# Attention scores as 32-row strip matmuls, with matching key masks, score bank layout and head-pair order

A Trainium2 kernel in raw Bass, reviewed for correctness before it was run.

## The reference

~~~python
import numpy as np
import jax
import jax.numpy as jnp
def _softmax(x, axis=-1):
    return jax.nn.softmax(x, axis=axis)
def _gelu(x):
    return jax.nn.gelu(x, approximate=True)
def _silu(x):
    return jax.nn.silu(x)
def _sigmoid(x):
    return jax.nn.sigmoid(x)
def _layernorm(x, axis=-1, eps=1e-05):
    m = jnp.mean(x, axis=axis, keepdims=True)
    v = jnp.var(x, axis=axis, keepdims=True)
    return (x - m) / jnp.sqrt(v + eps)
def _scatter_add(tgt, idx, src, axis=0):
    return tgt.at[idx].add(src)
def _segment_sum(src, seg, n):
    return jax.ops.segment_sum(src, seg, n)
kernel_name = 'mk_xattn_seq_d2_seqx_r8_344056'
def setup_inputs(seed: int=0):
    np.random.seed(seed)
    _w = jnp.asarray
    def _rec_inputs():
        import jax
        import jax.numpy as jnp
        _rk = jax.random.key(seed)
        x = 7.22e-05 + 1 * jax.random.normal(jax.random.fold_in(_rk, 1), (32, 64, 256), jnp.float32)
        _lenS = 64 - jax.random.randint(jax.random.fold_in(_rk, 7), (32,), 0, max(1, 64 // 4) + 1, jnp.int32)
        _lenS2 = 64 - jax.random.randint(jax.random.fold_in(_rk, 8), (32,), 0, max(1, 64 // 4) + 1, jnp.int32)
        _ctx_1024P = jax.random.normal(jax.random.fold_in(_rk, 11), (32, 16, 128), jnp.float32)
        _ctx_1024c = jax.random.dirichlet(jax.random.fold_in(_rk, 511), 0.3 * jnp.ones((16,), jnp.float32), (32, 64))
        _ctx_1024t = jnp.einsum('bsk,bkd->bsd', _ctx_1024c, _ctx_1024P)
        _ctx_1024t = _ctx_1024t * jax.lax.rsqrt(jnp.mean(jnp.square(_ctx_1024t)) + 1e-12) * 0.953939
        ctx_1024 = -0.000514642 + 1.00011 * (_ctx_1024t + 0.3 * jax.random.normal(jax.random.fold_in(_rk, 611), (32, 64, 128), jnp.float32))
        pos_1xS = jnp.broadcast_to(jnp.arange(64, dtype=jnp.int32), (1, 64))
        _validS = jnp.arange(64)[None, :] < _lenS[:, None]
        _validS2 = jnp.arange(64)[None, :] < _lenS2[:, None]
        _causal = jnp.tril(jnp.ones((64, 64), dtype=bool))
        mask_BxS_ik0 = jnp.where(jnp.broadcast_to(_validS[:, :], (32, 64)), 0, 1).astype(jnp.int32)
        return (x, ctx_1024, pos_1xS, mask_BxS_ik0)
    x, ctx_1024, pos_1xS, mask_BxS_ik0 = _rec_inputs()
    def _L0_xattn_setup():
        import jax, jax.numpy as jnp
        import numpy as np
        H = 256
        NH = 16
        HD = H // NH
        CH = 128
        CC = 128
        CHD = CC // NH
        I = 688
        B = 2
        L = 256
        LE = 128
        EPS = 1e-06
        def rms_norm(x, w):
            xf = x.astype(jnp.float32)
            var = jnp.mean(xf * xf, axis=-1, keepdims=True)
            return (w * (xf * jax.lax.rsqrt(var + EPS))).astype(x.dtype)
        def expert_mask(tt):
            vm = jnp.zeros(tt.shape, dtype=bool)
            vm = vm.at[:, :-1].set((tt[:, :-1] == 1) & (tt[:, 1:] == 1))
            return vm
        def rotate_half(x):
            d = x.shape[-1] // 2
            return jnp.concatenate([-x[..., d:], x[..., :d]], axis=-1)
        def apply_rotary(q, k, position_ids, seq_len):
            inv = 1.0 / 10000.0 ** (jnp.arange(0, HD, 2, dtype=jnp.float32) / HD)
            t = jnp.arange(seq_len, dtype=jnp.float32)
            freqs = jnp.outer(t, inv)
            emb = jnp.concatenate([freqs, freqs], axis=-1)
            cos = jnp.cos(emb)[position_ids][:, None].astype(q.dtype)
            sin = jnp.sin(emb)[position_ids][:, None].astype(q.dtype)
            return (q * cos + rotate_half(q) * sin, k * cos + rotate_half(k) * sin)
        def sdpa(q, k, v, causal):
            scale = 1.0 / np.sqrt(q.shape[-1])
            scores = jnp.einsum('bhqd,bhkd->bhqk', q * scale, k)
            if causal:
                mask = jnp.tril(jnp.ones((q.shape[-2], k.shape[-2]), dtype=bool))
                scores = jnp.where(mask, scores, jnp.finfo(jnp.float32).min)
            p = jax.nn.softmax(scores.astype(jnp.float32), axis=-1).astype(q.dtype)
            return jnp.einsum('bhqk,bhkd->bhqd', p, v)
        def heads(x, nh, hd):
            b, l, _ = x.shape
            return x.reshape(b, l, nh, hd).transpose(0, 2, 1, 3)
        key = jax.random.key(seed)
        ks = jax.random.split(key, 20)
        s = 0.02
        f32 = jnp.float32
        return {'hidden_states': jax.random.normal(ks[0], (B, L, H), f32), 'encoder_outputs': jax.random.normal(ks[1], (B, LE, CH), f32), 'token_type_ids': jax.random.randint(ks[2], (B, L), 0, 2, jnp.int32), 'position_ids': jnp.arange(L, dtype=jnp.int32)[None, :], 'ln_in_w': jnp.ones((H,), f32), 'ln_post_attn_w': jnp.ones((H,), f32), 'ln_post_cross_w': jnp.ones((H,), f32), 'v_qkv': jax.random.normal(ks[3], (H, 3 * H), f32) * s, 'l_qkv': jax.random.normal(ks[4], (H, 3 * H), f32) * s, 'v_dense': jax.random.normal(ks[5], (H, H), f32) * s, 'l_dense': jax.random.normal(ks[6], (H, H), f32) * s, 'cq_w': jax.random.normal(ks[7], (H, CC), f32) * s, 'ckv_w': jax.random.normal(ks[8], (CH, 2 * CC), f32) * s, 'cdense_w': jax.random.normal(ks[9], (CC, H), f32) * s, 'v_gate': jax.random.normal(ks[10], (H, I), f32) * s, 'v_up': jax.random.normal(ks[11], (H, I), f32) * s, 'v_down': jax.random.normal(ks[12], (I, H), f32) * s, 'l_gate': jax.random.normal(ks[13], (H, I), f32) * s, 'l_up': jax.random.normal(ks[14], (H, I), f32) * s, 'l_down': jax.random.normal(ks[15], (I, H), f32) * s}
    _L0_xattn_all = _L0_xattn_setup()
    _L0_xattn_in = {k: v for k, v in _L0_xattn_all.items() if k in ('ln_in_w', 'ln_post_attn_w', 'ln_post_cross_w', 'v_qkv', 'l_qkv', 'v_dense', 'l_dense', 'cq_w', 'ckv_w', 'cdense_w', 'v_gate', 'v_up', 'v_down', 'l_gate', 'l_up', 'l_down')}
    del _L0_xattn_all
    def _L1_xattn_setup():
        import jax, jax.numpy as jnp
        import numpy as np
        EPS = 1e-06
        def _rmsnorm(x, w):
            var = jnp.mean(jnp.square(x), axis=-1, keepdims=True)
            return x * jax.lax.rsqrt(var + EPS) * w
        key = jax.random.key(seed)
        ks = jax.random.split(key, 6)
        B, N, M = (4, 512, 256)
        d_model, memory_dim = (256, 128)
        hidden_states = jax.random.normal(ks[0], (B, N, d_model), dtype=jnp.float32)
        memory = jax.random.normal(ks[1], (B, M, memory_dim), dtype=jnp.float32)
        W_mem = jax.random.normal(ks[2], (d_model, memory_dim), dtype=jnp.float32) / np.sqrt(memory_dim)
        W_gate = jax.random.normal(ks[3], (d_model, 2 * d_model), dtype=jnp.float32) / np.sqrt(2 * d_model)
        b_gate = jax.random.normal(ks[4], (d_model,), dtype=jnp.float32) * 0.01
        norm_w = jnp.ones((d_model,), dtype=jnp.float32)
        return {'hidden_states': hidden_states, 'memory': memory, 'W_mem': W_mem, 'W_gate': W_gate, 'b_gate': b_gate, 'norm_w': norm_w}
    _L1_xattn_all = _L1_xattn_setup()
    _L1_xattn_in = {k: v for k, v in _L1_xattn_all.items() if k in ('W_mem', 'W_gate', 'b_gate', 'norm_w')}
    del _L1_xattn_all
    return {'x': x, 'ctx_1024': ctx_1024, 'pos_1xS': pos_1xS, 'mask_BxS_ik0': mask_BxS_ik0, 'L0_xattn_ln_in_w': _L0_xattn_in['ln_in_w'], 'L0_xattn_ln_post_attn_w': _L0_xattn_in['ln_post_attn_w'], 'L0_xattn_ln_post_cross_w': _L0_xattn_in['ln_post_cross_w'], 'L0_xattn_v_qkv': _L0_xattn_in['v_qkv'], 'L0_xattn_l_qkv': _L0_xattn_in['l_qkv'], 'L0_xattn_v_dense': _L0_xattn_in['v_dense'], 'L0_xattn_l_dense': _L0_xattn_in['l_dense'], 'L0_xattn_cq_w': _L0_xattn_in['cq_w'], 'L0_xattn_ckv_w': _L0_xattn_in['ckv_w'], 'L0_xattn_cdense_w': _L0_xattn_in['cdense_w'], 'L0_xattn_v_gate': _L0_xattn_in['v_gate'], 'L0_xattn_v_up': _L0_xattn_in['v_up'], 'L0_xattn_v_down': _L0_xattn_in['v_down'], 'L0_xattn_l_gate': _L0_xattn_in['l_gate'], 'L0_xattn_l_up': _L0_xattn_in['l_up'], 'L0_xattn_l_down': _L0_xattn_in['l_down'], 'L1_xattn_W_mem': _L1_xattn_in['W_mem'], 'L1_xattn_W_gate': _L1_xattn_in['W_gate'], 'L1_xattn_b_gate': _L1_xattn_in['b_gate'], 'L1_xattn_norm_w': _L1_xattn_in['norm_w']}
def reference(x, ctx_1024, pos_1xS, mask_BxS_ik0, L0_xattn_ln_in_w, L0_xattn_ln_post_attn_w, L0_xattn_ln_post_cross_w, L0_xattn_v_qkv, L0_xattn_l_qkv, L0_xattn_v_dense, L0_xattn_l_dense, L0_xattn_cq_w, L0_xattn_ckv_w, L0_xattn_cdense_w, L0_xattn_v_gate, L0_xattn_v_up, L0_xattn_v_down, L0_xattn_l_gate, L0_xattn_l_up, L0_xattn_l_down, L1_xattn_W_mem, L1_xattn_W_gate, L1_xattn_b_gate, L1_xattn_norm_w):
    import jax
    import jax.numpy as jnp
    def _L0_xattn_ref(hidden_states, encoder_outputs, token_type_ids, position_ids, ln_in_w, ln_post_attn_w, ln_post_cross_w, v_qkv, l_qkv, v_dense, l_dense, cq_w, ckv_w, cdense_w, v_gate, v_up, v_down, l_gate, l_up, l_down):
        import jax, jax.numpy as jnp
        import numpy as np
        H = 256
        NH = 16
        HD = H // NH
        CH = 128
        CC = 128
        CHD = CC // NH
        I = 688
        B = 2
        L = 256
        LE = 128
        EPS = 1e-06
        def rms_norm(x, w):
            xf = x.astype(jnp.float32)
            var = jnp.mean(xf * xf, axis=-1, keepdims=True)
            return (w * (xf * jax.lax.rsqrt(var + EPS))).astype(x.dtype)
        def expert_mask(tt):
            vm = jnp.zeros(tt.shape, dtype=bool)
            vm = vm.at[:, :-1].set((tt[:, :-1] == 1) & (tt[:, 1:] == 1))
            return vm
        def rotate_half(x):
            d = x.shape[-1] // 2
            return jnp.concatenate([-x[..., d:], x[..., :d]], axis=-1)
        def apply_rotary(q, k, position_ids, seq_len):
            inv = 1.0 / 10000.0 ** (jnp.arange(0, HD, 2, dtype=jnp.float32) / HD)
            t = jnp.arange(seq_len, dtype=jnp.float32)
            freqs = jnp.outer(t, inv)
            emb = jnp.concatenate([freqs, freqs], axis=-1)
            cos = jnp.cos(emb)[position_ids][:, None].astype(q.dtype)
            sin = jnp.sin(emb)[position_ids][:, None].astype(q.dtype)
            return (q * cos + rotate_half(q) * sin, k * cos + rotate_half(k) * sin)
        def sdpa(q, k, v, causal):
            scale = 1.0 / np.sqrt(q.shape[-1])
            scores = jnp.einsum('bhqd,bhkd->bhqk', q * scale, k)
            if causal:
                mask = jnp.tril(jnp.ones((q.shape[-2], k.shape[-2]), dtype=bool))
                scores = jnp.where(mask, scores, jnp.finfo(jnp.float32).min)
            p = jax.nn.softmax(scores.astype(jnp.float32), axis=-1).astype(q.dtype)
            return jnp.einsum('bhqk,bhkd->bhqd', p, v)
        def heads(x, nh, hd):
            b, l, _ = x.shape
            return x.reshape(b, l, nh, hd).transpose(0, 2, 1, 3)
        b, l, _ = hidden_states.shape
        vm = expert_mask(token_type_ids)[..., None]
        residual = hidden_states
        x = rms_norm(hidden_states, ln_in_w)
        mixed = jnp.where(vm, x @ v_qkv, x @ l_qkv)
        q, k, v = jnp.split(mixed, 3, axis=-1)
        q, k, v = (heads(q, NH, HD), heads(k, NH, HD), heads(v, NH, HD))
        q, k = apply_rotary(q, k, position_ids, l)
        ctx = sdpa(q, k, v, causal=True)
        ctx = ctx.transpose(0, 2, 1, 3).reshape(b, l, H)
        attn_out = jnp.where(vm, ctx @ v_dense, ctx @ l_dense)
        hidden_states = residual + attn_out
        ci = rms_norm(hidden_states, ln_post_cross_w)
        cq = heads(ci @ cq_w, NH, CHD)
        ckv = encoder_outputs @ ckv_w
        ck, cv = jnp.split(ckv, 2, axis=-1)
        ck, cv = (heads(ck, NH, CHD), heads(cv, NH, CHD))
        cctx = sdpa(cq, ck, cv, causal=False)
        cctx = cctx.transpose(0, 2, 1, 3).reshape(b, l, CC)
        hidden_states = hidden_states + cctx @ cdense_w
        mi = rms_norm(hidden_states, ln_post_attn_w)
        v_out = jax.nn.silu(mi @ v_gate) * (mi @ v_up) @ v_down
        l_out = jax.nn.silu(mi @ l_gate) * (mi @ l_up) @ l_down
        hidden_states = hidden_states + jnp.where(vm, v_out, l_out)
        return hidden_states
    def _L1_xattn_ref(hidden_states, memory, W_mem, W_gate, b_gate, norm_w):
        import jax, jax.numpy as jnp
        import numpy as np
        EPS = 1e-06
        def _rmsnorm(x, w):
            var = jnp.mean(jnp.square(x), axis=-1, keepdims=True)
            return x * jax.lax.rsqrt(var + EPS) * w
        D = hidden_states.shape[-1]
        memory_proj = jnp.einsum('bme,de->bmd', memory, W_mem)
        scores = jnp.einsum('bnd,bmd->bnm', hidden_states, memory_proj) / jnp.sqrt(jnp.float32(D))
        attn = jax.nn.softmax(scores, axis=-1)
        memory_context = jnp.einsum('bnm,bmd->bnd', attn, memory_proj)
        gate_input = jnp.concatenate([hidden_states, memory_context], axis=-1)
        gate = jax.nn.sigmoid(jnp.einsum('bnf,df->bnd', gate_input, W_gate) + b_gate)
        fused = hidden_states + gate * memory_context
        return _rmsnorm(fused, norm_w)
    x = _L0_xattn_ref(x, ctx_1024, mask_BxS_ik0, pos_1xS, L0_xattn_ln_in_w, L0_xattn_ln_post_attn_w, L0_xattn_ln_post_cross_w, L0_xattn_v_qkv, L0_xattn_l_qkv, L0_xattn_v_dense, L0_xattn_l_dense, L0_xattn_cq_w, L0_xattn_ckv_w, L0_xattn_cdense_w, L0_xattn_v_gate, L0_xattn_v_up, L0_xattn_v_down, L0_xattn_l_gate, L0_xattn_l_up, L0_xattn_l_down)
    x = _L1_xattn_ref(x, ctx_1024, L1_xattn_W_mem, L1_xattn_W_gate, L1_xattn_b_gate, L1_xattn_norm_w)
    return x
_drawn_inputs = setup_inputs
def setup_inputs(seed=0):
    import zlib
    import numpy as np
    out = dict(_drawn_inputs(seed))
    spreads = {'L0_xattn_ln_in_w': (1.0, 0.6),
     'L0_xattn_ln_post_attn_w': (1.0, 0.6),
     'L0_xattn_ln_post_cross_w': (1.0, 0.6),
     'L1_xattn_norm_w': (1.0, 0.2)}
    factors = {'L0_xattn_v_qkv': 8.0,
     'L0_xattn_v_dense': 8.0,
     'L0_xattn_cq_w': 55.379,
     'L0_xattn_v_gate': 5.726,
     'L0_xattn_v_up': 5.625,
     'L0_xattn_v_down': 5.718,
     'L1_xattn_b_gate': 52.029}
    for name, (base, spread) in spreads.items():
        noise = np.random.default_rng([zlib.crc32(name.encode()), seed]).standard_normal(out[name].shape)
        drawn = base * np.exp(spread * noise) if base else spread * noise
        out[name] = jnp.asarray(drawn.astype(out[name].dtype))
    for name, factor in factors.items():
        out[name] = (out[name] * factor).astype(out[name].dtype)
    return out
~~~

## The kernel before

This version passed the check below.

Parts that the change does not touch are left out, as marked.

~~~python
from contextlib import ExitStack
import numpy as np
import concourse.bass as bass
from concourse import mybir
F32 = mybir.dt.float32
F32R = mybir.dt.float32r
BF16 = mybir.dt.bfloat16
I32 = mybir.dt.int32
ALU = mybir.AluOpType
ACT = mybir.ActivationFunctionType
AX = mybir.AxisListType
P = 128
BATCH, SEQ, H = 32, 64, 256
NH, HD = 16, 16
CC, CHD = 128, 8
INTER = 688
N_TOK = BATCH * SEQ
TILES = 2
GT = TILES * P
GROUPS = N_TOK // GT
HC = H // P
REST = P // 2
JWS = [min(P, INTER - REST - j0) for j0 in range(0, INTER - REST, P)] + [REST]
NJ = len(JWS)
J0 = np.cumsum([0] + JWS).tolist()
PAIRS = NH // 2
EPS = 1e-6
NEG = -1.0e30
C_ID, C_H16, C_H8, C_CAUS, C_BLK, C_ROPE, C_IOTA, C_NEXT, C_END = np.cumsum(
    [0, P, 4, 8, SEQ, P, 2 * HD, 1, 1]).tolist()
def shape_constants():
    c = np.zeros((P, C_END), np.float32)
    row = np.arange(P)
    c[:, C_ID:C_ID + P] = np.eye(P)
    c[:, C_H16:C_H16 + 4] = (row[:, None] % 64) // HD == np.arange(4)
    c[:, C_H8:C_H8 + 8] = (row[:, None] % 64) // CHD == np.arange(8)
    c[:, C_CAUS:C_CAUS + SEQ] = np.where(np.arange(SEQ) <= row[:, None] % SEQ, 0, NEG)
    c[:, C_BLK:C_BLK + P] = np.where(row[:, None] // SEQ == row // SEQ, 0, NEG)
    inv = (np.float32(1.0) / np.float32(10000.0) ** (np.arange(0, HD, 2, dtype=np.float32) / np.float32(HD)))
    freq = np.outer(np.arange(SEQ, dtype=np.float32), inv.astype(np.float32)).astype(np.float32)
    sin = np.sin(freq)
    c[:SEQ, C_ROPE:C_ROPE + HD] = np.tile(np.cos(freq), (1, 2))
    c[:SEQ, C_ROPE + HD:C_ROPE + 2 * HD] = np.concatenate([-sin, sin], 1)
    c[:, C_IOTA] = row
    c[:, C_NEXT] = row % SEQ < SEQ - 1
    return c
def xattn_kernel(nc, d, out):
    ctx = ExitStack()
    with ctx:
        def sb(name, shape, dt=F32):
            return ctx.enter_context(nc.sbuf_tensor(name, shape, dt))
        def sem(name):
            return ctx.enter_context(nc.semaphore(name))
        w_qkv = [sb(f"w_qkv_{s}", [P, 2, HC, 3 * H], F32R) for s in ("hi", "lo")]
        w_gu = [sb(f"w_gu_{s}", [P, 2, HC, 2 * INTER], F32R) for s in ("hi", "lo")]
        w_down = [sb(f"w_down_{s}", [P, NJ, 2, H], F32R) for s in ("hi", "lo")]
        w_dense = [sb(f"w_dense_{s}", [P, HC, 2, H], F32R) for s in ("hi", "lo")]
        w_cq = sb("w_cq", [P, HC, CC])
        w_ckv = sb("w_ckv", [P, 2 * CC])
        w_cdense = sb("w_cdense", [P, H])
        w_mem = sb("w_mem", [P, HC, CC])
        w_memT = sb("w_memT", [P, 2 * H])
        w_gate = sb("w_gate", [P, HC, H])
        b_gate = sb("b_gate", [P, H])
        w_norm = sb("w_norm", [P, H])
        ln = sb("ln", [P, 3, HC])
        cst = sb("cst", [P, C_END])
        ident = cst[:, C_ID:C_ID + P]
        ident_h = sb("ident_h", [P, P], BF16)
        causal_h = sb("causal_h", [P, 8, SEQ], BF16)
        block_h = sb("block_h", [P, P], BF16)
        rope = sb("rope", [P, 2 * HD])
# ... lines 73 to 88 left out
        E = [sb(f"E{t}", [P, NH * SEQ]) for t in range(TILES)]
# ... lines 90 to 103 left out
        with nc.sbuf_tensor("raw", [P, 4, 3 * H], F32) as raw:
# ... lines 105 to 116 left out
        mwT = [sb(f"mwT{t}", [P, P]) for t in range(TILES)]
        mm = sb("mm", [P, TILES, 4])
        z = [sb(f"z{t}", [P, H]) for t in range(TILES)]
        pos_i = h3[0][0:SEQ, 0:P].bitcast(I32)
        type_parts = [(kT[0][:, 0:GT], 0, GT)] + [(buf[:, :], (k + 1) * GT, (k + 2) * GT) for k, buf in enumerate((z[0], z[1], h2[0], h2[1], h3[1]))]
        type_parts.append((h3m[0][:, :], 6 * GT, 8 * GT))
        w_gate2 = h3m[1][:, :].rearrange("p (c n) -> p c n", c=HC)
        pos_f = [h3[0][0:SEQ, P:2 * P], mwT[0][0:SEQ, :], mwT[1][0:SEQ, :]]
        xyz = [ctx.enter_context(nc.psum_tensor(f"xyz{t}", [P, 3, 512], F32)) for t in range(TILES)]
        xy = [xyz[t][:, 0:2, :] for t in range(TILES)]
        yz = [xyz[t][:, 1:3, :].rearrange("p b (a w) -> p (b a) w", w=P) for t in range(TILES)]
        X = [xy[t][:, 0, :] for t in range(TILES)]
        Y = [xy[t][:, 1, :] for t in range(TILES)]
        Z = [xyz[t][:, 2, :] for t in range(TILES)]
        B = [ctx.enter_context(nc.psum_tensor(f"b_ps{t}", [P, 512], F32)) for t in range(TILES)]
        C = [B[1], B[0]]
        names = """ld_cst ld_pos ld_types ld_type0 type0_step last_ready route0_ready ld_ln ld_wa ld_wb ld_x ld_xT ld_ca ld_cb ld_bias ld_norm
            wsplit_hi wsplit_lo cst_ready pos_step hot_ready rope_ps rope_ready zeroed type_step route_ready ld_types_t
            route_t_step route_t_ready small_ready cq_ready
            xh_ready xl_ready xv_hi xv_lo xs_hi xs_lo ssx r1v r1 roper
            qk_ps v_ps rope_a rope_b qkz_a_ready qkz_b_ready vb_ready q_ps k_ps qT_ready kc_ready kTa_ready kT_ready s_ps max_ready sub_ready exp_ready
            pT_psx pT_psy pT_readyx pT_ready pv_ps rec_ready att_ready attT_ps attT_hi attT_lo dense_ps h1a h1_ready ss1 r2v r2
            h1T_ps h1T_ready cq_ps ckv_ps cq_ev ck_ev cvb_ready cQ_ps cK_ps cqT_ready ckc_ready ckTa_ready ckT_ready cs_ps cmax csub cexp
            cpT_psx cpT_psy cpT_readyx cpT_ready cpv_ps crec catt_ready cattT_ps cattT_ready cdense_ps h2_ready ss2 r3v r3 mi_ready
            miT_ps mh_ready ml_ready mv_hi mv_lo ms_hi ms_lo gu_ps th_ready up_ready gt_ready hid_ready hid_hi hid_lo down_ps h3a h3_ready h3T_ps h3T_ready
            hw_ps hw_ready g1_ready g1b_ready mpg_ready fold_ps fold_ready ms_ps mmax mexp mrec mhalf mwT_ps mwT_ready gate_ps
            zb_ready tz_ready gm_ready fused_ready ss4 r4v r4 out_ready""".split()
        S = {n: sem(n) for n in names}
        def tl(n, t):
            return 2 * n + t + 1
        def add_turned(eng, t, b, done):
            rows = slice(b * SEQ, (b + 1) * SEQ)
            eng.tensor_tensor(qkz[t][rows, :, b * SEQ:(b + 1) * SEQ],
                              E[t][rows, 0:2 * H].rearrange("p (g c) -> p g c", g=8),
                              E[t][rows, 2 * H:4 * H].rearrange("p (g c) -> p g c", g=8), ALU.add).then_inc(done, 1)
        def expand(eng, t, groups, g0, g1, done):
            heads = NH // groups
            mask = cst[:, C_H16:C_H16 + 4] if heads == 4 else cst[:, C_H8:C_H8 + 8]
            shape = [P, g1 - g0, heads, SEQ]
            eng.tensor_tensor(kT[t][:, g0 * heads * SEQ:g1 * heads * SEQ].rearrange("p (g h k) -> p g h k", g=g1 - g0, h=heads),
                              kc[t][:, g0 * SEQ:g1 * SEQ].rearrange("p (g k) -> p g k", g=g1 - g0).unsqueeze(2).to_broadcast(shape),
                              mask.unsqueeze(1).unsqueeze(3).to_broadcast(shape), ALU.mult).then_inc(done, 1)
        def make_route(eng, k, step, done):
            ap, t0, t1 = type_parts[k]
            count = max(k, 1)
            eng.tensor_scalar(ap, ap.bitcast(I32), 1.0, None, ALU.is_equal).then_inc(step, 1)
            eng.wait_ge(step, count)
            hot = ap.rearrange("p (b s) -> p b s", s=SEQ)
            eng.tensor_tensor(route[:, t0:t1].rearrange("p (b s) -> p b s", s=SEQ)[:, :, 0:SEQ - 1],
                              hot[:, :, 0:SEQ - 1], hot[:, :, 1:SEQ], ALU.mult).then_inc(done, 1)
        def half(n, t, b):
            return 4 * n + 2 * t + b + 1
        def first(n):
            return isinstance(n, int) and n == 0
        stage = [raw[:, k, :] for k in range(4)]
        split = []
        for e, k in enumerate("vl"):
            for c in range(HC):
                split.append((d[f"L0_xattn_{k}_qkv"][c * P:(c + 1) * P, :], (0, c), w_qkv[0][:, e, c, :], w_qkv[1][:, e, c, :], P, 3 * H))
        N_QKV = len(split)
        for e, k in enumerate("vl"):
            split.append((d[f"L0_xattn_{k}_dense"].rearrange("(c p) n -> p c n", p=P), None, w_dense[0][:, :, e, :], w_dense[1][:, :, e, :], P, 2 * H))
        N_DENSE = len(split)
        for g, nm in enumerate(("gate", "up")):
            for e, k in enumerate("vl"):
                for c in range(HC):
                    cols = slice(g * INTER, (g + 1) * INTER)
                    split.append((d[f"L0_xattn_{k}_{nm}"][c * P:(c + 1) * P, :], (2, c), w_gu[0][:, e, c, cols], w_gu[1][:, e, c, cols], P, INTER))
        N_GU = len(split)
        for e, k in enumerate("vl"):
            split.append((d[f"L0_xattn_{k}_down"][0:3 * P, :].rearrange("(j p) n -> p j n", p=P), None,
                          w_down[0][:, 0:3, e, :], w_down[1][:, 0:3, e, :], P, 3 * H))
            for j in range(3, NJ):
                split.append((d[f"L0_xattn_{k}_down"][J0[j]:J0[j + 1], :], None,
                              w_down[0][0:JWS[j], j, e, :], w_down[1][0:JWS[j], j, e, :], JWS[j], H))
        NSTAGE = len(stage)
# ... lines 193 to 198 left out
        FIRST = """
# ... lines 200 to 206 left out
        STEADY = """
# ... lines 208 to 212 left out
        LAST = """
            miT:0 mlp:0 hid:0 mlp:1 hid:1 mlp:2 mlp:3 hid:2 hid:3 mlp:4 hid:4 mlp:5 hid:5 down:0 down:1 h3T:0 h3T:1
            hw:0 hw:1 mscore:0 mscore:1 attnT:0 attnT:1 gate:0 gate:1"""
        STAGE_B = "miT mlp hid down h3T hw mscore attnT gate".split()
        def run(eng, steps):
            def one(order, a, b, more=True):
                for name, i in [s.split(":") for s in order.split()]:
                    ahead = name.startswith("next_")
# ... lines 221 to 231 left out
        def _(sp):
            def load_xT(n):
                if not first(n):
                    sp.wait_ge(S["xl_ready"], n)
                sp.dma_start(xT[:, :, :], d["xT"][:, bass.ds(n * GT, GT)].rearrange("(c p) n -> p c n", p=P)).then_inc(S["ld_xT"], 16)
            def load_x(n):
                if not first(n):
                    sp.wait_ge(S["h1_ready"], tl(n, 1) - 2)
                sp.dma_start(x_sb[:, :, :], d["x"][bass.ds(n * GT, GT), :].rearrange("(t p) h -> p t h", p=P)).then_inc(S["ld_x"], 16)
            def load_ctx_a(n):
                if not first(n):
                    sp.wait_ge(S["ckv_ps"], tl(n, 1) - 2)
                sp.dma_start(ctxT_a[:, :], d["ctxT"][:, bass.ds(n * GT, GT)]).then_inc(S["ld_ca"], 16)
            def load_ctx_b(n):
                if not first(n):
                    sp.wait_ge(S["ms_ps"], tl(n, 1) - 2)
                sp.dma_start(ctxT_b[:, :], d["ctxT"][:, bass.ds(n * GT, GT)]).then_inc(S["ld_cb"], 16)
            def store(n):
                for t in range(TILES):
                    sp.wait_ge(S["out_ready"], tl(n, t))
                    sp.dma_start(out[bass.ds(n * GT + t * P, P), :], z[t][:, :]).then_inc(stored[t], 16)
            def load_raw(k):
                src, _, _, _, rows, cols = split[k]
# ... lines 255 to 263 left out
            sp.dma_start(types_t[:, :, :].rearrange("p a i -> p (a i)"), d["types_t"]).then_inc(S["ld_types_t"], 16)
            sp.dma_start(cst[:, :], d["consts"]).then_inc(S["ld_cst"], 16)
            for k in range(N_QKV, 2 * N_QKV):
                load_raw(k)
# ... lines 268 to 300 left out
        def _(act):
            def wsplit(n, k):
# ... lines 303 to 305 left out
                act.wait_ge(wload[k % NSTAGE], 16 * (k // NSTAGE + 1))
                act.activation(hi, staged(k), ACT.Copy, scale=ln[:, norm[0], norm[1]:norm[1] + 1] if norm else 1.0).then_inc(S["wsplit_hi"], 1)
            def square_sum(src, scratch, k, t, done):
                act.activation(scratch, src, ACT.Square, scale=H ** -0.5, accum_out=ss[:, k, t:t + 1]).then_inc(done, 1)
            def xsplit(n, t):
                act.wait_ge(S["ld_xT"], 16 * n + 16)
# ... lines 312 to 319 left out
            def rope_v(n, t):
# ... lines 321 to 323 left out
                for b in range(2):
                    rows = slice(b * SEQ, (b + 1) * SEQ)
                    for e in range(2):
                        act.activation(vb[t][e * SEQ:(e + 1) * SEQ, b, :, e, 0:HD], v[rows, :, e, :], ACT.Copy,
                                       scale=rstd[rows, 0, t:t + 1]).then_inc(S["vb_ready"], 1)
            def qkT(n, t):
                act.wait_ge(S["q_ps"], tl(n, t))
                act.activation(qT[t][:, :, :], Z[t][:, :].rearrange("p (g q) -> p g q", g=4), ACT.Copy).then_inc(S["qT_ready"], 1)
            def score(n, t):
                for b in range(2):
                    act.wait_ge(S["sub_ready"], half(n, t, b))
                    act.activation(E[t][:, b * 512:(b + 1) * 512], E[t][:, b * 512:(b + 1) * 512], ACT.Exp,
                                   scale=HD ** -0.5).then_inc(S["exp_ready"], 1)
            def probT(n, t):
                act.wait_ge(S["pT_psx"], tl(n, t))
                act.activation(pT[t][:, 0:4, :], X[t].rearrange("p (a q) -> p a q", a=4), ACT.Copy).then_inc(S["pT_readyx"], 1)
            def ctxT(n, t):
                act.wait_ge(S["attT_ps"], tl(n, t))
# ... lines 342 to 348 left out
            def cproj(n, t):
                act.wait_ge(S["ckv_ps"], tl(n, t))
                for b in range(2):
                    rows = slice(b * SEQ, (b + 1) * SEQ)
                    act.activation(qkz[t][rows, 2:4, b * SEQ:(b + 1) * SEQ],
                                   X[t][rows, 0:CC].rearrange("p (g c) -> p g c", g=2), ACT.Copy).then_inc(S["ck_ev"], 1)
                v = X[t][:, CC:2 * CC].rearrange("p (a e k) -> p a e k", e=2, k=CHD)
                for b in range(2):
                    rows = slice(b * SEQ, (b + 1) * SEQ)
                    for e in range(2):
                        act.activation(vb[t][e * SEQ:(e + 1) * SEQ, b, :, e, HD - CHD:HD], v[rows, :, e, :], ACT.Copy).then_inc(S["cvb_ready"], 1)
            def cqkT(n, t):
                act.wait_ge(S["cQ_ps"], tl(n, t))
                act.activation(qT[t][:, 0:2, :], Z[t][:, 0:2 * P].rearrange("p (g q) -> p g q", g=2), ACT.Copy).then_inc(S["cqT_ready"], 1)
            def cscore(n, t):
                for b in range(2):
                    act.wait_ge(S["csub"], half(n, t, b))
                    act.activation(E[t][:, b * 512:(b + 1) * 512], E[t][:, b * 512:(b + 1) * 512], ACT.Exp,
                                   scale=CHD ** -0.5).then_inc(S["cexp"], 1)
            def cprobT(n, t):
                act.wait_ge(S["cpT_psx"], tl(n, t))
                act.activation(pT[t][:, 0:4, :], X[t].rearrange("p (a q) -> p a q", a=4), ACT.Copy).then_inc(S["cpT_readyx"], 1)
            def cctxT(n, t):
                act.wait_ge(S["cattT_ps"], tl(n, t))
# ... lines 373 to 381 left out
            def mlp(n, j):
# ... lines 383 to 385 left out
                elif not first(n):
                    act.wait_ge(S["hid_lo"], NJ * n)
                act.activation(th[j % 2][0:JWS[j], :], B[(j + 1) % 2][0:JWS[j], 0:GT], ACT.Tanh, scale=0.5).then_inc(S["th_ready"], 1)
                if j == NJ - 1:
                    act.activation(up_rest[:, :], B[(j + 1) % 2][REST:P, 0:GT], ACT.Copy).then_inc(S["up_ready"], 1)
            def hid_hi(n, j):
                act.wait_ge(S["hid_ready"], NJ * n + j + 1)
# ... lines 393 to 423 left out
        def _(dve):
# ... lines 425 to 487 left out
            def rope_q(n, t):
# ... lines 489 to 499 left out
                dve.tensor_tensor(turned[:, :, 0:hd2], qk[:, :, hd2:HD], table(HD, HD + hd2), ALU.mult).then_inc(S["rope_b"], 1)
                dve.tensor_tensor(turned[:, :, hd2:HD], qk[:, :, 0:hd2], table(HD + hd2, 2 * HD), ALU.mult).then_inc(S["rope_b"], 1)
                dve.wait_ge(S["rope_b"], 4 * n + 2 * t + 2)
                add_turned(dve, t, 1, S["qkz_b_ready"])
            def compact(t, groups, done):
                dve.tensor_reduce(kc[t][:, 0:groups * SEQ].rearrange("p (g k) -> p g k", g=groups),
                                  Y[t][:, 0:groups * P].rearrange("p (g b k) -> p g k b", g=groups, b=2), AX.X, ALU.add).then_inc(done, 1)
            def qkT(n, t):
                dve.wait_ge(S["k_ps"], tl(n, t))
# ... lines 509 to 514 left out
                expand(dve, t, 4, 0, 2, S["kTa_ready"])
            def max_sub(t, n, s_ps, max_ready, sub_ready):
                for b in range(2):
                    s = xy[t][:, b, :].rearrange("p (h k) -> p h k", k=SEQ)
                    heads = slice(b * PAIRS, (b + 1) * PAIRS)
                    dve.wait_ge(s_ps, half(n, t, b))
                    dve.tensor_reduce(mx[:, t, heads], s, AX.X, ALU.max).then_inc(max_ready, 1)
                    dve.wait_ge(max_ready, half(n, t, b))
                    dve.tensor_tensor(E[t][:, b * 512:(b + 1) * 512].rearrange("p (h k) -> p h k", k=SEQ), s,
                                      mx[:, t, heads].unsqueeze(2).to_broadcast([P, PAIRS, SEQ]), ALU.subtract).then_inc(sub_ready, 1)
            def score(n, t):
                max_sub(t, n, S["s_ps"], S["max_ready"], S["sub_ready"])
            def probT(n, t):
                dve.wait_ge(S["pT_psy"], tl(n, t))
                dve.tensor_copy(pT[t][:, 4:8, :], Y[t].rearrange("p (a q) -> p a q", a=4)).then_inc(S["pT_ready"], 1)
            def normed(n, t, hd, pv_ps, rec_ready, done):
                o = yz[t][:, :, 0:4 * (hd + 1)].rearrange("p a (b e d) -> p b a e d", b=2, e=2)
                dve.wait_ge(pv_ps, tl(n, t))
                for b in range(2):
                    rows = slice(b * SEQ, (b + 1) * SEQ)
                    dve.reciprocal(rec[rows, t, :].rearrange("p (a e) -> p a e", e=2), o[rows, b, :, :, hd]).then_inc(rec_ready, 1)
                for b in range(2):
                    rows = slice(b * SEQ, (b + 1) * SEQ)
                    dve.wait_ge(rec_ready, half(n, t, b))
                    dve.tensor_tensor(att[t][rows, 0:NH * hd].rearrange("p (a e d) -> p a e d", a=PAIRS, e=2), o[rows, b, :, :, 0:hd],
                                      rec[rows, t, :].rearrange("p (a e) -> p a e", e=2).unsqueeze(3).to_broadcast([SEQ, PAIRS, 2, hd]),
                                      ALU.mult).then_inc(done, 1)
            def pv(n, t):
                normed(n, t, HD, S["pv_ps"], S["rec_ready"], S["att_ready"])
            def routed_add(out_, ps, rest, n, t, mid, done):
                dve.scalar_tensor_tensor(out=out_, in0=ps[:, 0:H], scalar=route_t[:, 0, bass.ds(2 * n + t, 1)], in1=rest,
                                         op0=ALU.mult, op1=ALU.add).then_inc(mid, 1)
                dve.wait_ge(mid, tl(n, t))
                dve.scalar_tensor_tensor(out=out_, in0=ps[:, H:2 * H], scalar=route_t[:, 1, bass.ds(2 * n + t, 1)], in1=out_,
                                         op0=ALU.mult, op1=ALU.add).then_inc(done, 1)
            def ctxT(n, t):
                dve.wait_ge(S["attT_hi"], tl(n, t))
# ... lines 552 to 558 left out
            def cproj(n, t):
                dve.wait_ge(S["cq_ps"], tl(n, t))
                dve.wait_ge(S["r2"], tl(n, t))
                for b in range(2):
                    rows = slice(b * SEQ, (b + 1) * SEQ)
                    dve.tensor_scalar(qkz[t][rows, 0:2, b * SEQ:(b + 1) * SEQ],
                                      Y[t][rows, 0:CC].rearrange("p (g c) -> p g c", g=2),
                                      rstd[rows, 1, t:t + 1], None, ALU.mult).then_inc(S["cq_ev"], 1)
            def cqkT(n, t):
                dve.wait_ge(S["cK_ps"], tl(n, t))
# ... lines 569 to 573 left out
            def cprobT(n, t):
                dve.wait_ge(S["cpT_psy"], tl(n, t))
                dve.tensor_copy(pT[t][:, 4:8, :], Y[t].rearrange("p (a q) -> p a q", a=4)).then_inc(S["cpT_ready"], 1)
            def cpv(n, t):
                normed(n, t, CHD, S["cpv_ps"], S["crec"], S["catt_ready"])
# ... lines 579 to 583 left out
            def mi_(n, t):
                dve.wait_ge(S["r3"], tl(n, t))
                dve.tensor_scalar(mi[t][:, :], h2[t][:, :], rstd[:, 2, t:t + 1], None, ALU.mult).then_inc(S["mi_ready"], 1)
            def miT(n, t):
                dve.wait_ge(S["mh_ready"], n + 1)
# ... lines 589 to 611 left out
            def mscore(n, t):
                dve.wait_ge(S["ms_ps"], tl(n, t))
                dve.tensor_reduce(mm[:, t, 0:1], C[t][:, 0:P], AX.X, ALU.max, negate=True).then_inc(S["mmax"], 1)
            def attnT(n, t):
                dve.wait_ge(S["mexp"], tl(n, t))
                dve.reciprocal(mm[:, t, 2:3], mm[:, t, 1:2]).then_inc(S["mrec"], 1)
                dve.wait_ge(S["mrec"], tl(n, t))
                dve.tensor_scalar(mm[:, t, 3:4], mm[:, t, 2:3], 0.5, None, ALU.mult).then_inc(S["mhalf"], 1)
            def gate(n, t):
                dve.wait_ge(S["gate_ps"], tl(n, t))
# ... lines 622 to 640 left out
        def _(pool):
            pool.dma_start(type_parts[0][0].bitcast(I32), d["types"][0, 0:GT].partition_broadcast(P)).then_inc(S["ld_type0"], 16)
            for k in range(2):
                pool.dma_start(pos_i[:, k * SEQ:(k + 1) * SEQ], d["pos"][0, :].partition_broadcast(SEQ)).then_inc(S["ld_pos"], 16)
# ... lines 645 to 648 left out
            for t in range(TILES):
                pool.memset(qkz[t][:, :, :], 0.0).then_inc(S["zeroed"], 1)
                pool.memset(vb[t][:, :, :, :, :], 0.0).then_inc(S["zeroed"], 1)
            pool.wait_ge(S["zeroed"], 2 * TILES)
            for t in range(TILES):
                for e in range(2):
                    rows = slice(e * SEQ, (e + 1) * SEQ)
                    pool.memset(vb[t][rows, :, :, e, HD:HD + 1], 1.0).then_inc(S["zeroed"], 1)
                    pool.wait_ge(S["zeroed"], 2 * TILES + 2 * t + e + 1)
            def inv_rms(k, t, n, sums, mid, done):
                pool.wait_ge(sums, tl(n, t))
                pool.tensor_tensor(var[:, k, t:t + 1], ss[:, k, t:t + 1], pow_eps[:, 1:2], ALU.add).then_inc(mid, 1)
                pool.wait_ge(mid, tl(n, t))
                pool.tensor_tensor(rstd[:, k, t:t + 1], var[:, k, t:t + 1], pow_eps[:, 0:1], ALU.pow).then_inc(done, 1)
            def route_v_lo(n, s, lo_ready, v_ready):
                m = route[:, bass.ds(n * GT, GT)].unsqueeze(1).to_broadcast([P, HC, GT])
# ... lines 665 to 715 left out
        def _(pe):
# ... lines 717 to 721 left out
            def table(n, t):
                pe.wait_ge(S["ld_cst"], 16)
                pe.wait_ge(S["hot_ready"], 1)
                pe.matmul(Z[0][:, 0:2 * HD], pos_f[1], cst[0:SEQ, C_ROPE:C_ROPE + 2 * HD], start=True, stop=True).then_inc(S["rope_ps"], 1)
            def qkv(n, t):
                cols = slice(t * P, (t + 1) * P)
                pe.wait_ge(S["xv_hi"], n + 1)
                if first(n):
                    pe.wait_ge(S["wsplit_lo"], 4)
                    pe.wait_ge(S["zeroed"], 4 * TILES)
                else:
                    pe.wait_ge(S["h2_ready"], tl(n, t) - 2)
                for o, a, b, done in ((X[t], 0, 2 * H, S["qk_ps"]), (Y[t][:, 0:H], 2 * H, 3 * H, S["v_ps"])):
                    for e in range(2):
                        if e == 1:
                            pe.wait_ge(S["xs_hi"], n + 1)
                        for c in range(HC):
                            for s in range(2):
                                pe.matmul(o, xs[e][0][:, c, cols], w_qkv[s][:, e, c, a:b], start=(e == 0 and c == 0 and s == 0), stop=False)
                    pe.wait_ge(S["xs_lo"], n + 1)
                    for e in range(2):
                        for c in range(HC):
                            last = pe.matmul(o, xs[e][1][:, c, cols], w_qkv[0][:, e, c, a:b], start=False, stop=(e == 1 and c == HC - 1))
                    last.then_inc(done, 1)
            def turn(n, t, groups, q_ps, k_ps):
                for g in range(groups):
                    last = pe.transpose(Z[t][:, g * P:(g + 1) * P], qkz[t][:, g, :], ident)
                last.then_inc(q_ps, 1)
                for g in range(groups):
                    last = pe.transpose(Y[t][:, g * P:(g + 1) * P], qkz[t][:, groups + g, :], ident)
                last.then_inc(k_ps, 1)
            def qkT(n, t):
                pe.wait_ge(S["qkz_a_ready"], tl(n, t))
                pe.wait_ge(S["qkz_b_ready"], tl(n, t))
                pe.wait_ge(S["vb_ready"], 4 * tl(n, t))
                if t == 1 and not first(n):
                    pe.wait_ge(S["ml_ready"], n)
                turn(n, t, 4, S["q_ps"], S["k_ps"])
            def score(n, t):
                pe.wait_ge(S["qT_ready"], tl(n, t))
                for b in range(2):
                    pe.wait_ge(S[("kTa_ready", "kT_ready")[b]], tl(n, t))
                    pe.matmul(xy[t][:, b, :], ident_h[:, :], causal_h[:, :, :].rearrange("p h k -> p (h k)"), start=True, stop=False)
                    for g in (2 * b, 2 * b + 1):
                        last = pe.matmul(xy[t][:, b, (g % 2) * GT:(g % 2 + 1) * GT], qT[t][:, g, :], kT[t][:, g * GT:(g + 1) * GT],
                                         start=False, stop=(g % 2 == 1))
                    last.then_inc(S["s_ps"], 1)
            def turn_probs(n, t, exp_ready, psx, psy):
                for a in range(PAIRS):
                    if a % 4 == 0:
                        pe.wait_ge(exp_ready, half(n, t, a // 4))
                    last = pe.transpose(xy[t][:, a // 4, (a % 4) * P:(a % 4 + 1) * P], E[t][:, a * P:(a + 1) * P], ident)
                    if a == 3:
                        last.then_inc(psx, 1)
                last.then_inc(psy, 1)
            def probT(n, t):
                turn_probs(n, t, S["exp_ready"], S["pT_psx"], S["pT_psy"])
            def apply(t, hd, done):
                for a in range(PAIRS):
                    last = pe.matmul(yz[t][:, a, 0:4 * (hd + 1)], pT[t][:, a, :], vb[t][:, :, a, :, HD - hd:HD + 1], start=True, stop=True)
                last.then_inc(done, 1)
            def pv(n, t):
                pe.wait_ge(S["pT_readyx"], tl(n, t))
                pe.wait_ge(S["pT_ready"], tl(n, t))
                apply(t, HD, S["pv_ps"])
            def ctxT(n, t):
                pe.wait_ge(S["att_ready"], half(n, t, 1))
                for c in range(HC):
                    last = pe.transpose(Y[t][:, c * P:(c + 1) * P], att[t][:, c * P:(c + 1) * P], ident)
                last.then_inc(S["attT_ps"], 1)
            def dense(n, t):
                pe.wait_ge(S["attT_lo"], tl(n, t))
                if first(n):
                    pe.wait_ge(S["wsplit_lo"], N_DENSE)
                for c in range(HC):
                    last = split_product(X[t], [attT[t][s][:, c, :] for s in range(2)],
                                         [w_dense[s][:, c, :, :].rearrange("p e n -> p (e n)") for s in range(2)],
                                         start=(c == 0), stop=(c == HC - 1))
                last.then_inc(S["dense_ps"], 1)
            def h1T_(n, t):
                pe.wait_ge(S["h1_ready"], tl(n, t))
                for c in range(HC):
                    last = pe.transpose(Z[t][:, c * P:(c + 1) * P], h1[t][:, c * P:(c + 1) * P], ident)
                last.then_inc(S["h1T_ps"], 1)
            def cproj(n, t):
                pe.wait_ge(S["ld_ca"], 16 * n + 16)
                pe.wait_ge(S["h1T_ready"], tl(n, t))
                if first(n):
                    pe.wait_ge(S["ld_wa"], 16 * (HC + 2))
                    pe.wait_ge(S["cq_ready"], HC)
                pe.matmul(X[t][:, 0:2 * CC], ctxT_a[:, t * P:(t + 1) * P], w_ckv[:, :], start=True, stop=True).then_inc(S["ckv_ps"], 1)
                for c in range(HC):
                    last = pe.matmul(Y[t][:, 0:CC], h1T[t][:, c, :], w_cq[:, c, :], start=(c == 0), stop=(c == HC - 1))
                last.then_inc(S["cq_ps"], 1)
            def cqkT(n, t):
                pe.wait_ge(S["cq_ev"], 2 * tl(n, t))
                pe.wait_ge(S["ck_ev"], 2 * tl(n, t))
                turn(n, t, 2, S["cQ_ps"], S["cK_ps"])
            def cscore(n, t):
                pe.wait_ge(S["cqT_ready"], tl(n, t))
                pe.wait_ge(S["cvb_ready"], 4 * tl(n, t))
                for g in range(2):
                    pe.wait_ge(S[("ckTa_ready", "ckT_ready")[g]], tl(n, t))
                    pe.matmul(xy[t][:, g, :], qT[t][:, g, :], kT[t][:, g * 512:(g + 1) * 512], start=True, stop=True).then_inc(S["cs_ps"], 1)
            def cprobT(n, t):
                turn_probs(n, t, S["cexp"], S["cpT_psx"], S["cpT_psy"])
            def cpv(n, t):
                pe.wait_ge(S["cpT_readyx"], tl(n, t))
                pe.wait_ge(S["cpT_ready"], tl(n, t))
                apply(t, CHD, S["cpv_ps"])
            def cctxT(n, t):
                pe.wait_ge(S["catt_ready"], half(n, t, 1))
                pe.transpose(Y[t][:, 0:CC], att[t][:, 0:CC], ident).then_inc(S["cattT_ps"], 1)
            def cdense(n, t):
                pe.wait_ge(S["cattT_ready"], tl(n, t))
                pe.matmul(X[t][:, 0:H], cattT[t], w_cdense[:, :], start=True, stop=True).then_inc(S["cdense_ps"], 1)
            def miT(n, t):
                for t in range(TILES):
                    pe.wait_ge(S["mi_ready"], tl(n, t))
                    for c in range(HC):
                        last = pe.transpose(Z[1][:, c * GT + t * P:c * GT + (t + 1) * P], mi[t][:, c * P:(c + 1) * P], ident)
                last.then_inc(S["miT_ps"], 1)
            def mlp(n, j):
                w, bank = JWS[j], B[(j + 1) % 2]
                pe.wait_ge(S["mv_hi"], n + 1)
                if first(n) and j == 0:
                    pe.wait_ge(S["wsplit_lo"], N_GU)
                if j >= 2:
                    pe.wait_ge(S["hid_ready"], NJ * n + j - 1)
                elif not first(n):
                    pe.wait_ge(S["gm_ready"], tl(n, j) - 2)
                for g, (c0, c1) in enumerate([(J0[j], J0[j] + w), (INTER + REST + J0[j], INTER + REST + J0[j] + w)] if j < NJ - 1 else
                                             [(INTER - REST, INTER + REST)]):
                    o = bank[0:c1 - c0, g * GT:(g + 1) * GT]
                    for e in range(2):
                        if e == 1:
                            pe.wait_ge(S["ms_hi"], n + 1)
                        for c in range(HC):
                            for s in range(2):
                                pe.matmul(o, w_gu[s][:, e, c, c0:c1], ms[e][0][:, c, :], start=(e == 0 and c == 0 and s == 0), stop=False)
# ... lines 862 to 877 left out
            def h3T_(n, t):
# ... lines 879 to 881 left out
                pe.wait_ge(S["ld_cb"], 16 * n + 16)
                pe.matmul(C[t][:, H:2 * H], ctxT_b[:, t * P:(t + 1) * P], w_memT[:, 0:H], start=True, stop=True).then_inc(S["h3T_ps"], 1)
            def hw(n, t):
                pe.wait_ge(S["h3T_ready"], tl(n, t))
# ... lines 886 to 896 left out
            def mscore(n, t):
# ... lines 898 to 900 left out
                pe.matmul(C[t][:, 0:P], hwT[t], ctxT_b[:, t * P:(t + 1) * P], start=False, stop=True)
                pe.matmul(C[t][:, H:2 * H], ctxT_b[:, t * P:(t + 1) * P], w_memT[:, H:2 * H], start=True, stop=True).then_inc(S["ms_ps"], 1)
            def attnT(n, t):
                pe.wait_ge(S["mexp"], tl(n, t))
                pe.wait_ge(S["mpg_ready"], tl(n, t))
                pe.transpose(C[t][:, P:2 * P], mw[t], ident).then_inc(S["mwT_ps"], 1)
            def gate(n, t):
                pe.wait_ge(S["mwT_ready"], tl(n, t))
                pe.matmul(C[t][:, 0:H], mwT[t][:, :], mp[t], start=True, stop=True)
                pe.matmul(C[t][:, H:2 * H], mwT[t][:, :], mpg[t][:, :], start=True, stop=True).then_inc(S["gate_ps"], 1)
            run(pe, dict(table=table, qkv=qkv, qkT=qkT, score=score, probT=probT, pv=pv, ctxT=ctxT, dense=dense, h1T=h1T_, cproj=cproj,
                         cqkT=cqkT, cscore=cscore, cprobT=cprobT, cpv=cpv, cctxT=cctxT, cdense=cdense, miT=miT, mlp=mlp,
                         down=down, h3T=h3T_, hw=hw, fold=fold, mscore=mscore, attnT=attnT, gate=gate))
def kernel(**inputs):
# ... lines 915 to 932 left out
    for name, v in feeds.items():
        v = np.ascontiguousarray(v)
        arrays[f"in_{name}_dram"] = v
        d[name] = nc.dram_tensor(f"in_{name}_dram", v.shape, mybir.dt.from_np(v.dtype), kind="ExternalInput").ap()
    out = nc.dram_tensor("out_0_dram", (N_TOK, H), F32, kind="ExternalOutput").ap()
# ... lines 938 to 941 left out
~~~

## The change

Each score product used a full 128-row contraction over keys that were mostly masked zeros. The change cuts the contraction into four 32-row strips (two batches by two halves of a head group), so four small matmuls occupy different row groups of the array and the expanded key tile is half as wide. Each half `hp` gets its own PSUM bank, and the causal mask is laid into both banks first, with the strips accumulating on it. `apply` reorders the head pairs so that the transposed probabilities meet the right values.

~~~diff
--- before.py
+++ after.py
@@ -25,16 +25,17 @@
 J0 = np.cumsum([0] + JWS).tolist()
 PAIRS = NH // 2
 EPS = 1e-6
 NEG = -1.0e30
+RG = 32
 C_ID, C_H16, C_H8, C_CAUS, C_BLK, C_ROPE, C_IOTA, C_NEXT, C_END = np.cumsum(
-    [0, P, 4, 8, SEQ, P, 2 * HD, 1, 1]).tolist()
+    [0, P, 2, 4, SEQ, P, 2 * HD, 1, 1]).tolist()
 def shape_constants():
     c = np.zeros((P, C_END), np.float32)
     row = np.arange(P)
     c[:, C_ID:C_ID + P] = np.eye(P)
-    c[:, C_H16:C_H16 + 4] = (row[:, None] % 64) // HD == np.arange(4)
-    c[:, C_H8:C_H8 + 8] = (row[:, None] % 64) // CHD == np.arange(8)
+    c[:, C_H16:C_H16 + 2] = (row[:, None] % RG) // HD == np.arange(2)
+    c[:, C_H8:C_H8 + 4] = (row[:, None] % RG) // CHD == np.arange(4)
     c[:, C_CAUS:C_CAUS + SEQ] = np.where(np.arange(SEQ) <= row[:, None] % SEQ, 0, NEG)
     c[:, C_BLK:C_BLK + P] = np.where(row[:, None] // SEQ == row // SEQ, 0, NEG)
     inv = (np.float32(1.0) / np.float32(10000.0) ** (np.arange(0, HD, 2, dtype=np.float32) / np.float32(HD)))
     freq = np.outer(np.arange(SEQ, dtype=np.float32), inv.astype(np.float32)).astype(np.float32)
@@ -149,10 +150,10 @@
             eng.tensor_tensor(qkz[t][rows, :, b * SEQ:(b + 1) * SEQ],
                               E[t][rows, 0:2 * H].rearrange("p (g c) -> p g c", g=8),
                               E[t][rows, 2 * H:4 * H].rearrange("p (g c) -> p g c", g=8), ALU.add).then_inc(done, 1)
         def expand(eng, t, groups, g0, g1, done):
-            heads = NH // groups
-            mask = cst[:, C_H16:C_H16 + 4] if heads == 4 else cst[:, C_H8:C_H8 + 8]
+            heads = NH // groups // 2
+            mask = cst[:, C_H16:C_H16 + 2] if heads == 2 else cst[:, C_H8:C_H8 + 4]
             shape = [P, g1 - g0, heads, SEQ]
             eng.tensor_tensor(kT[t][:, g0 * heads * SEQ:g1 * heads * SEQ].rearrange("p (g h k) -> p g h k", g=g1 - g0, h=heads),
                               kc[t][:, g0 * SEQ:g1 * SEQ].rearrange("p (g k) -> p g k", g=g1 - g0).unsqueeze(2).to_broadcast(shape),
                               mask.unsqueeze(1).unsqueeze(3).to_broadcast(shape), ALU.mult).then_inc(done, 1)
@@ -756,17 +757,27 @@
                 pe.wait_ge(S["vb_ready"], 4 * tl(n, t))
                 if t == 1 and not first(n):
                     pe.wait_ge(S["ml_ready"], n)
                 turn(n, t, 4, S["q_ps"], S["k_ps"])
+            def strip_scores(t, g, groups, masked, done):
+                w = 2 * SEQ * 4 // groups
+                for b in range(2):
+                    q = slice(b * SEQ, (b + 1) * SEQ)
+                    for hp in range(2):
+                        rows = slice(b * SEQ + hp * RG, b * SEQ + (hp + 1) * RG)
+                        last = pe.matmul(xy[t][q, hp, g * w:(g + 1) * w], qT[t][rows, g, q], kT[t][rows, g * w:(g + 1) * w],
+                                         start=not masked, stop=True, skip_group_check=True)
+                        if g == groups - 1 and b == 1:
+                            last.then_inc(done, 1)
             def score(n, t):
                 pe.wait_ge(S["qT_ready"], tl(n, t))
-                for b in range(2):
-                    pe.wait_ge(S[("kTa_ready", "kT_ready")[b]], tl(n, t))
-                    pe.matmul(xy[t][:, b, :], ident_h[:, :], causal_h[:, :, :].rearrange("p h k -> p (h k)"), start=True, stop=False)
-                    for g in (2 * b, 2 * b + 1):
-                        last = pe.matmul(xy[t][:, b, (g % 2) * GT:(g % 2 + 1) * GT], qT[t][:, g, :], kT[t][:, g * GT:(g + 1) * GT],
-                                         start=False, stop=(g % 2 == 1))
-                    last.then_inc(S["s_ps"], 1)
+                for hp in range(2):
+                    pe.matmul(xy[t][:, hp, :], ident_h[:, :], causal_h[:, :, :].rearrange("p h k -> p (h k)"), start=True, stop=True,
+                              skip_group_check=True)
+                for g in range(4):
+                    if g % 2 == 0:
+                        pe.wait_ge(S[("kTa_ready", "kT_ready")[g // 2]], tl(n, t))
+                    strip_scores(t, g, 4, True, S["s_ps"])
             def turn_probs(n, t, exp_ready, psx, psy):
                 for a in range(PAIRS):
                     if a % 4 == 0:
                         pe.wait_ge(exp_ready, half(n, t, a // 4))
@@ -776,10 +787,11 @@
                 last.then_inc(psy, 1)
             def probT(n, t):
                 turn_probs(n, t, S["exp_ready"], S["pT_psx"], S["pT_psy"])
             def apply(t, hd, done):
-                for a in range(PAIRS):
-                    last = pe.matmul(yz[t][:, a, 0:4 * (hd + 1)], pT[t][:, a, :], vb[t][:, :, a, :, HD - hd:HD + 1], start=True, stop=True)
+                for k in range(PAIRS):
+                    a = 2 * (k % 4) + k // 4 if hd == HD else 4 * (k % 4 // 2) + 2 * (k // 4) + k % 2
+                    last = pe.matmul(yz[t][:, a, 0:4 * (hd + 1)], pT[t][:, k, :], vb[t][:, :, a, :, HD - hd:HD + 1], start=True, stop=True)
                 last.then_inc(done, 1)
             def pv(n, t):
                 pe.wait_ge(S["pT_readyx"], tl(n, t))
                 pe.wait_ge(S["pT_ready"], tl(n, t))
@@ -821,9 +833,9 @@
                 pe.wait_ge(S["cqT_ready"], tl(n, t))
                 pe.wait_ge(S["cvb_ready"], 4 * tl(n, t))
                 for g in range(2):
                     pe.wait_ge(S[("ckTa_ready", "ckT_ready")[g]], tl(n, t))
-                    pe.matmul(xy[t][:, g, :], qT[t][:, g, :], kT[t][:, g * 512:(g + 1) * 512], start=True, stop=True).then_inc(S["cs_ps"], 1)
+                    strip_scores(t, g, 2, False, S["cs_ps"])
             def cprobT(n, t):
                 turn_probs(n, t, S["cexp"], S["cpT_psx"], S["cpT_psy"])
             def cpv(n, t):
                 pe.wait_ge(S["cpT_readyx"], tl(n, t))
~~~

## The check

The check is the build for the chip, then a run in the instruction-level simulator with its race detector on. The run must end, and the outputs must be finite and agree with the reference within bounds. The ways it can end:

A. it passes
B. a data race: two accesses to the same memory (SBUF, PSUM or DRAM) that nothing orders, a PSUM bank conflict among them
C. a semaphore race: a wait that different increments can meet, or an increment or clear that is not ordered with a wait and can change what the wait sees
D. deadlock or hang: instructions wait on each other for ever, whether the build finds the cycle, the simulator stops, or the run times out
E. NaN or inf turns up in an output or on the way
F. wrong values: finite, but they differ from the reference by more than the check allows
G. a read of memory that was never written or still holds another tile's data, or an access out of bounds
H. the build refuses the kernel: no space, an operand or instruction that the hardware rules do not allow, or a check of the builder such as low-precision accumulation
I. the chip stops the program with an error

## The review, before the run

**Masks and layout (safe).** In `expand`, `heads = NH // groups // 2` gives 2 for self attention and 4 for cross attention. The new constant columns test `(row % RG) // HD` and `(row % RG) // CHD`. kT uses 4·2·64 = 512 columns, or 2·4·64 = 512. `w = 2 * SEQ * 4 // groups` gives 128 or 256, which matches the stride of `expand`.

**Head order (safe).**
- Self: bank hp, column g·128 + h·64 holds head 4g+2hp+h. Transposed block k = 4hp+g must therefore meet pair 2g+hp, and `2 * (k % 4) + k // 4` gives that.
- Cross: bank hp, column g·256 + h·64 holds head 8g+4hp+h. The pair is 4g+2hp+h//2, and the second formula gives that.
- The row maxima stay in bank order and are used only inside `max_sub`.

**Written bits (safe).** The causal matmul has `start=True` over all 128 partitions and 512 columns of a bank, so the strips with `start=False` add to it. In the cross case the `start=True` of g=1 clears only bits. The data of g=0 is already complete and stays.

**Row tiles against each other (safe).** Rows 0–31 always write bank 0, partitions 0–63; rows 32–63 bank 1, partitions 0–63; rows 64–95 bank 0, partitions 64–127; rows 96–127 bank 1, partitions 64–127. No bank and quadrant gets two different row tiles.

**Counts (safe).** `if g == groups - 1 and b == 1` fires for hp=0 and then hp=1. That is two increments per tile, as `half(n, t, b)` expects. At the first increment every write to bank 0 has been issued and finished in order, and only bank 1 is still being written.

**Legality (some doubt).** The strips have K=32, M=64, row start up to 96 and output start 0 or 64. The Trainium skill's TensorE page lists starts 0/32/64/96 and measures four row tiles. No tile position is passed, so the builder has to infer it.

**Cross attention banks (safe).** g=0 now writes both X and Y after `ckTa_ready`. That signal follows the DVE reduction that reads Y. The reads of X are covered by `ck_ev` and `cvb_ready`.

**Self attention banks (least trust).** Bank hp=1 of `xy[t]` is `Y[t]`. `turn` has just put the transposed keys there, and DVE's `compact` reads them with `Y[t][:, 0:groups * P]`, which is all 512 columns.

The old `score` waited for `kTa_ready` before its first matmul and for `kT_ready` before touching bank 1. Both come after `compact`. The new `score` waits only for `pe.wait_ge(S["qT_ready"], tl(n, t))` and then issues the causal matmul into hp=0 and hp=1. The wait for `kTa_ready` comes later, inside `for g in range(4)`.

`qT_ready` is raised by ACT's copy out of Z, which waits for `q_ps` alone. `q_ps` is raised before the key transposes are even issued. So `qT_ready` says nothing about the DVE read of Y.

On time, the ACT copy of 512 columns is about 0.57 µs and overlaps the key transposes. DVE's `compact` starts only at `k_ps` and takes about 0.66 µs. The mask write can land while `compact` reads, or before it. That is a write-after-read race and a PSUM bank conflict between PE and DVE, and kc would receive sums of the mask values 0 and -1e30.

Only an accident of the step order could close it, if PE passed some other DVE signal raised after `compact` of the same tile. With steps paired as `qkT:0 qkT:1 score:0 score:1`, PE's `qkT:1` waits for the rope results of tile 1, which DVE would produce before `compact` of tile 0. The left-out schedule could interleave otherwise, but no visible wait does the job.

bank 0 is safe, since the reads of X finish before `qkz_a_ready` and `qkz_b_ready`, which PE's `qkT` waited for.

Chances: A 11, B 70, C 1, D 1, E 1, F 4, G 1, H 10, I 1.

Forecast: B

## The result

The version failed with a data race.

~~~text
PsumBankConflict: PSUM bank conflict (core 0): PE WRITE(xyz0) and the earlier DVE READ(xyz0) both use PSUM bank 1, partitions 0-31, and nothing orders them: the earlier instruction is DVE instruction #30 and engine PE is only synchronized with DVE instructions through #29. Two engines may not access one 2048-byte PSUM bank within the same 32-partition quadrant at the same time, reads included and whether or not their bytes overlap (here partitions 0-127 on DVE and 0-127 on PE): the bank is one single-ported RAM per partition and the hardware does not arbitrate. On trn2 the NEFF runs to completion and NRT reports TRAINIUM_NC_ERROR_TYPE_PSUM_COLLISION (NRT_EXEC_COMPLETED_WITH_ERR, code 1004), a colliding read can return corrupted data and a colliding Activation or DVE write is mostly dropped; measured for every pairing of a PE write, an Activation read or write and a DVE read or write in one block, clean across quadrants and across banks. Order the two with a semaphore wait, or put them on different banks. (neuron-cc's scheduler fences such pairs, in a pass concourse does not run; Tile serializes the accesses to each PSUM bank.)
Prior Instruction I-977 : DVE TensorReduce wait:S[k_ps]>=1 out=[dt.float32@att0_set:[[256, 128], [1, 256]]] in=[dt.float32@xyz0_set+512:[[1536, 128], [128, 4], [1, 64], [64, 2]]] op=AluOpType.add axis=AxisListType.X  update:S[kc_ready]++1
Current Instruction I-2488 :  PE Matmult out=[dt.float32@xyz0_set+512:[[1536, 128], [1, 512]]] in=[dt.bfloat16@causal_h_set:[[512, 128], [1, 512]], dt.bfloat16@ident_h_set:[[128, 128], [1, 128]]] start_tensor_calc=True stop_tensor_calc=True tile_size=(128, 128) tile_position=(0, 0) 
~~~

## The repair

A later version passed the same check. Against the failing version:

~~~diff
--- before.py
+++ after.py
@@ -764,24 +764,25 @@
                     q = slice(b * SEQ, (b + 1) * SEQ)
                     for hp in range(2):
                         rows = slice(b * SEQ + hp * RG, b * SEQ + (hp + 1) * RG)
                         last = pe.matmul(xy[t][q, hp, g * w:(g + 1) * w], qT[t][rows, g, q], kT[t][rows, g * w:(g + 1) * w],
                                          start=not masked, stop=True, skip_group_check=True)
                         if g == groups - 1 and b == 1:
                             last.then_inc(done, 1)
             def score(n, t):
                 pe.wait_ge(S["qT_ready"], tl(n, t))
+                pe.wait_ge(S["kTa_ready"], tl(n, t))
                 for hp in range(2):
                     pe.matmul(xy[t][:, hp, :], ident_h[:, :], causal_h[:, :, :].rearrange("p h k -> p (h k)"), start=True, stop=True,
                               skip_group_check=True)
                 for g in range(4):
-                    if g % 2 == 0:
-                        pe.wait_ge(S[("kTa_ready", "kT_ready")[g // 2]], tl(n, t))
+                    if g == 2:
+                        pe.wait_ge(S["kT_ready"], tl(n, t))
                     strip_scores(t, g, 4, True, S["s_ps"])
             def turn_probs(n, t, exp_ready, psx, psy):
                 for a in range(PAIRS):
                     if a % 4 == 0:
                         pe.wait_ge(exp_ready, half(n, t, a // 4))
                     last = pe.transpose(xy[t][:, a // 4, (a % 4) * P:(a % 4 + 1) * P], E[t][:, a * P:(a + 1) * P], ident)
                     if a == 3:
                         last.then_inc(psx, 1)
                 last.then_inc(psy, 1)
~~~

## Which parts matter

Each of these was run through the same check:

- only the part of the repair at lines 773 to 773 (from `for hp in range(2):`) of the failing version: passed the check
- only the part of the repair at lines 777 to 778 (from `if g % 2 == 0:`) of the failing version: failed with a data race, as before

## Why

The fault is in `score` on PE. It waits only for `pe.wait_ge(S["qT_ready"], tl(n, t))` and then lets the causal fill loop `for hp in range(2):` write both score banks at once. The wait on `kTa_ready` comes afterwards, inside `for g in range(4):`.

Bank `hp` = 1 of `xy[t]` is `Y[t]`. `turn` has just transposed the four key groups into it, and `compact` on DVE reads them from `Y[t][:, 0:groups * P]`. With four groups that is all 512 columns.

`qT_ready` comes from ACT's copy of Z, which waits for `q_ps`. `q_ps` is attached to the last query transpose, ahead of the key transposes in PE's order, and `k_ps` to the last key transpose. So `qT_ready` can be reached before `compact` has begun. PE's own program order puts the fill after the transposes, but nothing orders the fill after the DVE read.

The message shows this pair. The earlier instruction is a TensorReduce that waits for `S[k_ps]>=1` and updates `kc_ready`. It reads `xyz0_set+512` with counts 4, 64 and 2, which is `compact` on bank 1 of tile 0. Since `tl(0, 0)` = 1, this is n = 0, t = 0.

The current instruction is the Matmult of `causal_h` and `ident_h` into `xyz0_set+512`, 512 columns, which is the fill with `hp` = 1. PE is synchronised with DVE only through instruction #29, and the read is #30.

In the version before, the fill sat inside the loop over `b`. It waited for `kTa_ready` before bank 0 and `kT_ready` before bank 1. Moving the fill out of that loop kept the matmuls and left those waits behind.

The repair's line `pe.wait_ge(S["kTa_ready"], tl(n, t))`, placed before the fills, removes the fault. `kTa_ready` is raised by DVE's `expand`, which reads the `kc` that `compact` wrote, so it follows the read of Y. This line alone passed the check. It is a real wait between reader and writer, so it cures the fault and does not merely silence the detector.

The other part turns `if g % 2 == 0:` into `if g == 2:` with a wait on `kT_ready` only. Run alone, it failed with a data race as before. It drops a wait that the new line makes redundant and has no share in the cure. By itself it leaves no wait on `kTa_ready` in `score` at all.

The strips, half-width masks, `skip_group_check=True` and the new pair order in `apply` are unchanged in the version that passed, so they are not at fault.

A wait placed only before the `hp` = 1 fill would free the bank 0 fill to start earlier. That is not run.

The evidence does not settle which DVE instruction is #29, since the step order and parts of the DVE code are left out. It also does not settle whether the fill would really land before or during the read in time. The message reports a missing order and no wrong value.

## On a chip

It could do harm on a chip. The Trainium skill's PSUM page measures a TensorE write against a VectorE access in one bank and quadrant as a collision error with status 1004, with colliding reads mostly returning wrong data. By the code, a fill that lands wholly before `compact` would raise nothing and hand mask values to `kc`; whether either happens depends on timing that no run shows.

## The review in hindsight

The review was right and named the exact pair. The deciding step was asking what `qT_ready` proves: "`q_ps` is raised before the key transposes are even issued. So `qT_ready` says nothing about the DVE read of Y." It got there by identifying bank 1 with `Y[t]`, finding its last reader in `compact`, and comparing the old place of the `kTa_ready` and `kT_ready` waits with the new one.

It also considered whether PE could be covered by some other DVE signal from a later step, and reasoned that under paired steps PE would be covered only up to work issued before `compact`. The message agrees in form: PE is synchronised through #29 and the read is #30.

The doubt about strip operand legality, given 10 for H, did not come true, since the repaired version passes with the same strips. That doubt was reasonable while the builder's inference of the tile position was not visible. One phrase is loose: `q_ps` rises when the last query transpose completes, so the key transposes may already have been issued by then. The conclusion stands, since `q_ps` waits for no key transpose and for no DVE read. No other flaw in the argument on the missing order shows.

## What to carry to other kernels

When an instruction is hoisted out of a loop, list every wait that stood before it there and find which earlier access each one protected. A wait that looks like an operand's ready signal may also be the only thing that keeps a new write off a PSUM bank another engine is still reading.

For a PSUM bank that is used again, find every other engine that still reads or writes it, and check for each that a signal waited on is raised only after completion of its last access. A signal raised by another engine's copy out of a different bank does not show that, unless that engine had first waited for that access.
